# A change to a kernel

A Trainium2 kernel in raw Bass. Each change is traced through the code before it is run; then its result is given, and at the end why.

## The inputs

From the reference program:

~~~python
kernel_name = 'mk_gnn_preln_d2_gnn_r8_6b447d'
~~~

The reference program's inputs, by name, type and shape:

~~~text
x: float32 [1250, 512]
src: int32 [40000]
dst: int32 [40000]
edge_type_32: int32 [40000]
edge_weight1: float32 [40000, 1]
L0_gnn_bases: float32 [8, 512, 512]
L0_gnn_w_comp: float32 [32, 8]
L0_gnn_h_bias: float32 [512]
L1_gnn_W: float32 [512, 512]
L1_gnn_b: float32 [512]
~~~

## The kernel

This version passes the check below. Parts that the changes do not touch are left out, as marked.

~~~python
import concourse.bass as bass
from concourse import mybir
from contextlib import ExitStack
def gnn_kernel(nc, x, src, dst, etype, ew, bases, w_comp, h_bias, W1, b1, out):
    f32, bf16, f16 = mybir.dt.float32, mybir.dt.bfloat16, mybir.dt.float16
    i32, u32, u16 = mybir.dt.int32, mybir.dt.uint32, mybir.dt.uint16
    ALU = mybir.AluOpType
    ACT = mybir.ActivationFunctionType
    AX = mybir.AxisListType
    P = 128
    N, D = x.shape
    E = src.shape[0]
    R, NB = w_comp.shape
    FT = D // P
    NT = -(-N // P)
    ROWS = [min(P, N - P * i) for i in range(NT)]
    GD = P // NB
    NG = -(-N // GD)
    TG = P // GD
    NGP = NT * TG
# ... lines 21 to 24 left out
    C0 = -(-T0 // P)
    T0P = T0 + UN
    CW = NT * GD
    EP, EC = 125, E // 125
    assert EP * EC == E
    PAD_DST = float(1 << 20)
    EPS = 1e-5
    PIECE = 256
    PIECES = NB * FT * D // PIECE
    assert PIECES % 2 == 0 and 1 + PIECES // 2 <= SURE
    LEAD = 3
    NPB = 4
    rec_d = nc.dram_tensor("edge_records", [E + P, 4], f32, kind="Internal").ap()
    tab0_d = nc.dram_tensor("rows_layer0", [N, D], f32, kind="Internal").ap()
    cum_d = nc.dram_tensor("running_counts", [T0 + 1, P, CW], u16, kind="Internal").ap()
    parts_d = nc.dram_tensor("bases_parts", [NB, P, 2 * FT * D], f16, kind="Internal").ap()
    wt_d = nc.dram_tensor("w1_transposed", [P, FT * D], f32, kind="Internal").ap()
    ctx = ExitStack()
    with ctx:
        def sb(name, shape, dt):
            return ctx.enter_context(nc.sbuf_tensor(name, shape, dt))
        def sem(name):
            return ctx.enter_context(nc.semaphore(name))
        Z = sb("Z", [P, NG, D], f32)
        gath = sb("gath", [P, UN, D], f32)
        base_ring = gath[:, :, :].rearrange("p k d -> p (k d)").bitcast(f16).rearrange(
            "p (r s f o) -> p r s f o", r=2, s=2, f=FT)
# ... lines 52 to 57 left out
        whole = chunk_data[:, 0:FT * D].rearrange("p (h n) -> p h n", h=2)
        raw = chunk_data[:, 0:(TG + 1) * CW].bitcast(u16).rearrange("p (r g c) -> p r g c", r=2, c=CW)
        w1t = chunk_data[:, FT * D:2 * FT * D].bitcast(f16).rearrange("p (s f o) -> p s f o", s=2, f=FT)
        gained = chunk_data[:, 2 * FT * D:2 * FT * D + NT * P // 2].bitcast(u16).rearrange("p (a d) -> p a d", a=NT)
        slots = sb("slots", [1, T0P], i32)
        ends = sb("ends", [1, NGP + 1], i32)
# ... lines 64 to 69 left out
        b1_t = snap[:, :, :, :].rearrange("p h k c -> p (h k c)").bitcast(f32)[:, 0:D]
        iota_b = sb("iota_b", [P, CW], bf16)
        ident = sb("ident", [P, P], f32)
        iota_f = sb("iota_f", [P, P], f32)
        ones = sb("ones", [P, P], f32)
        part_f = sb("part_f", [P, 1], f32)
# ... lines 76 to 78 left out
        mv = sb("mv", [P, NT, 2], f32)
        rstd = sb("rstd", [P, NT], f32)
        nmr = sb("nmr", [P, NT], f32)
        eps_t = sb("eps_t", [P, 1], f32)
# ... lines 83 to 91 left out
        SC_BASE, SC_W, SC_U, NSC = NGP, NGP + 1, NGP + 2, NGP + 3
# ... lines 93 to 96 left out
        scale, unscale = scale_i[:, :].bitcast(f32), unscale_i[:, :].bitcast(f32)
        m_g = sb("m_g", [P, TG], f32)
        unscale_g = bound[:, 0:NGP]
        unscale_n = sb("unscale_n", [P, NT], f32)
# ... lines 101 to 113 stand in the diff
            late_at[0] += words(dt, n)
            assert late_at[0] <= NG * D
            return flat[:, a:late_at[0]].bitcast(dt)
        x_sb = early(f32, NT * D).rearrange("p (t d) -> p t d", t=NT)
        w_sb = early(f32, FT * D).rearrange("p (c i) -> p c i", c=FT)
        wt_sb = early(f32, FT * D).rearrange("p (f o) -> p f o", f=FT)
        iota_i = early(i32, CW)
        e_src, e_dst, e_typ, e_nxt = (early(i32, EC)[0:EP, :] for _ in range(4))
        e_wt = early(f32, EC)[0:EP, :]
        rec = early(f32, EC * 4)[0:EP, :].rearrange("p (c k) -> p c k", k=4)
        past = early(f32, 4)
        viol = early(f32, EC)[0:EP, :]
        viol_s = early(f32, 1)[0:EP, :]
        t_i = early(i32, EC)[0:EP, :]
        ga, gb = (early(bf16, EC)[0:EP, :] for _ in range(2))
        flat_ga, flat_gb = (early(bf16, n * EC)[0:EP, :] for n in (NT, TG))
        oh_ga, oh_gb = (a.rearrange("p (a c) -> p a c", c=EC) for a in (flat_ga, flat_gb))
        pm_i = early(i32, 4)
        pm_f = early(f32, 4)
        squares = early(f32, FT * D)
        b_row = early(f32, D)[0:1, :]
        m_j, m_a = (early(f32, n) for n in (TG, NT))
# ... lines 136 to 144 stand in the diff
        so_rec = early(f32, 4)[0:EP, :]
        so_dst = early(i32, 1)[0:EP, :]
        so_grp = early(f32, 1)[0:EP, :]
        so_oh = early(f32, NGP)[0:EP, :]
        so_prod = early(f32, NGP)[0:EP, :]
        so_posf = early(f32, 1)[0:EP, :]
# ... lines 151 to 160 stand in the diff
        MID_AT = -(-late_at[0] // D) * D
        late_at[0] = MID_AT
        offs = late(u32, C0)
        gsc = late(f32, C0)
        padr = late(f32, C0 * P * 4).rearrange("p (c e k) -> p c e k", c=C0, k=4)
        blk_i = late(i32, 1)
        part_of = late(u32, T0P)
        tile_of = late(f32, T0P)
        outside = late(f32, T0P)
        blk = late(f32, 1)
        wc = late(f32, NB)
        wbm = late(f32, 4)
        wblk = late(f32, 4 * NB).rearrange("p (t b) -> p t b", t=4)
        PS = ctx.enter_context(nc.psum_tensor("PS", [P, 8, D], f32))
        iota_ps = PS[:, 7, 0:GD]
# ... lines 176 to 178 left out
        s_xin = sem("s_xin")
        s_win = sem("s_win")
# ... lines 181 to 185 left out
        s_ident = sem("s_ident")
# ... lines 187 to 189 left out
        s_cnt = sem("s_cnt")
        s_flag = sem("s_flag")
        s_deg = sem("s_deg")
        s_deg_sqrt = sem("s_deg_sqrt")
# ... lines 194 to 199 stand in the diff
        s_sq0 = sem("s_sq0")
        s_sq_zero = sem("s_sq_zero")
        s_piece = sem("s_piece")
        s_brow = sem("s_brow")
# ... lines 204 to 217 left out
        s_tb = sem("s_tb")
        s_oht = sem("s_oht")
        s_types = sem("s_types")
        s_look = sem("s_look")
        s_adx = sem("s_adx")
        s_val = sem("s_val")
        s_wparts = sem("s_wparts")
        s_stat0 = sem("s_stat0")
        s_sd0 = sem("s_sd0")
        s_nmr0 = sem("s_nmr0")
        s_h0 = sem("s_h0")
        s_tab0 = sem("s_tab0")
        s_wtr = sem("s_wtr")
        s_wev = sem("s_wev")
        s_wt_out = sem("s_wt_out")
        s_zero_src = sem("s_zero_src")
        s_zero_dma = sem("s_zero_dma")
# ... lines 235 to 284 left out
        s_out = sem("s_out")
        PASSES = [list(range(i, min(i + 4, NT))) for i in range(0, NT, 4)]
        GROUPS = [list(range(TG * i, min(TG * (i + 1), NG))) for i in range(NT)]
# ... lines 288 to 296 stand in the diff
        def counts_of(j, s=0):
            home = Z[:, TG * (j // 2) + SLOT_H:TG * (j // 2) + TG, :].rearrange("p s d -> p (s d)").bitcast(f16)
            at = NT * P * (2 * (j % 2) + s)
            return home[:, at:at + NT * P].rearrange("p (a d) -> p a d", a=NT)
        def parts(i, k, s):
            return nslot(i, k).bitcast(f16)[:, D * s:D * (s + 1)]
        def zparts(g, s):
            return Z[:, g, :].bitcast(f16)[:, D * s:D * (s + 1)]
# ... lines 305 to 324 left out
        def kept(p, c):
            tiles, ops = PASSES[p], []
            if all(r == P for r in (ROWS[i] for i in tiles)):
                there = Z[:, TG * tiles[0]:TG * (tiles[-1] + 1), :].rearrange("p (t s) d -> p t (s d)", s=TG)
                at = D * SLOT_XT + P * c
                return [(there[:, :, at:at + P], PS[:, c, 0:P * len(tiles)].rearrange("p (t n) -> p t n", n=P))]
            for k, i in enumerate(tiles):
                ops.append((nslot(i, SLOT_XT)[:, P * c:P * c + ROWS[i]], PS[:, c, P * k:P * k + ROWS[i]]))
# ... lines 333 to 338 left out
        def _(sp):
# ... lines 340 to 342 left out
            sp.dma_start(e_nxt[EP - 1:EP, 0:EC - 1], dst[1 + (EP - 1) * EC:E].rearrange("(p c) -> p c", p=1)).then_inc(s_edges, 16)
# ... lines 344 to 346 left out
            full = N // P
            sp.dma_start(x_sb[:, 0:full, :], x[0:full * P, :].rearrange("(t p) d -> p t d", p=P)).then_inc(s_xin, 16)
            sp.dma_start(x_sb[0:ROWS[-1], full, :], x[full * P:N, :]).then_inc(s_xin, 16)
            for t in range(4):
                sp.dma_start(wc[R * t:R * (t + 1), :], w_comp[:, :]).then_inc(s_wc, 16)
            sp.dma_start(w_sb, W1.rearrange("(c p) i -> p c i", p=P)).then_inc(s_win, 16)
            sp.dma_start(b_row, b1.rearrange("(p d) -> p d", p=1)).then_inc(s_brow, 16)
            sp.wait_ge(s_rec, 5)
# ... lines 355 to 366 stand in the diff
            sp.wait_ge(s_zero_src, 1)
            sp.dma_start(cum_d[0, :, :], snap[:, 0, 0, :]).then_inc(s_zero_dma, 16)
            def zero(a, b):
# ... lines 370 to 380 stand in the diff
                    if n is not None:
                        if h or not isinstance(n, int):
                            sp.wait_ge(s_sq, n + h)
# ... lines 384 to 409 left out
            def load_whole(n):
                for h in range(2):
# ... lines 412 to 414 left out
                    if n < NB:
                        sp.dma_start(there.rearrange("p (f o) -> p f o", o=D),
                                     bases[n, P * FT // 2 * h:P * FT // 2 * (h + 1), :].rearrange("(f p) o -> p f o", p=P)
                                     ).then_inc(s_whole[h], 16)
                    else:
                        sp.dma_start(there, wt_d[:, FT * D // 2 * h:FT * D // 2 * (h + 1)]).then_inc(s_whole[h], 16)
# ... lines 421 to 425 left out
            sp.dma_start(hb_t, h_bias.rearrange("(p d) -> p d", p=1).to_broadcast([P, D])).then_inc(s_bias, 16)
            sp.dma_start(b1_t, b1.rearrange("(p d) -> p d", p=1).to_broadcast([P, D])).then_inc(s_bias, 16)
# ... lines 428 to 442 left out
            for p, tiles in enumerate(PASSES):
                for b in range(NB if p else 0):
                    sp.wait_ge(s_base_used, n - 1)
                    if b == 1:
                        for i in PASSES[p - 1]:
                            sp.dma_start(nslot(i, SLOT_X)[0:ROWS[i], :], x[P * i:P * i + ROWS[i], :]).then_inc(s_xre[i], 16)
# ... lines 449 to 460 left out
            for i in PASSES[-1]:
                sp.dma_start(nslot(i, SLOT_X)[0:ROWS[i], :], x[P * i:P * i + ROWS[i], :]).then_inc(s_xre[i], 16)
            for i in range(NT):
                sp.wait_ge(s_res, i + 1)
                sp.dma_start(out[P * i:P * i + ROWS[i], :], nslot(i, SLOT_X1)[0:ROWS[i], :]).then_inc(s_out, 16)
            sp.wait_ge(s_out, 16 * NT)
        @block.gpsimd
        def _(pool):
# ... lines 469 to 473 left out
            pool.wait_ge(s_ident, 1)
            nc.gpsimd.tensor_copy(expand, ident[:, :].unsqueeze(2).to_broadcast([P, P, R])).then_inc(s_expand, 1)
# ... lines 476 to 486 left out
            pool.wait_ge(s_offs, 1)
            for c in range(C0):
                pool.indirect_dma_start(
                    out=padr[:, c, :, :].rearrange("p e k -> p (e k)"), out_offset=None, in_=rec_d[:, :],
# ... lines 491 to 498 stand in the diff
                h = k // HALF
                if k % HALF == 0:
                    pool.wait_ge(s_staged, h + 1 if i is None else i * 2 + (h + 1))
                if i is not None:
                    pool.wait_ge(s_mm, (i - 1) * UN + (k + 1))
                    pool.nop(nofuse=True)
                pool.indirect_dma_start(
# ... lines 506 to 511 stand in the diff
                for k in range(UN):
                    gather(k, i)
            bodies = bodies_of(pool)
# ... lines 515 to 519 left out
            for i in range(NT):
                xs = nslot(i, SLOT_X)[0:ROWS[i], :]
                pool.wait_ge(s_xre[i], 16)
                nc.gpsimd.tensor_tensor(xs, xs, hb_t[0:ROWS[i], :], ALU.add).then_inc(s_xb, 1)
        @block.scalar
        def _(act):
# ... lines 526 to 531 stand in the diff
            act.wait_ge(s_win, 16)
            for k, a, r in ((SQ_EW, e_wt, EP), (SQ_WC, wc, P), (SQ_W, w_sb.rearrange("p c i -> p (c i)"), P), (SQ_B, b_row, 1)):
# ... lines 534 to 566 stand in the diff
                for k in range(UN):
                    h = k // HALF
                    if k or i is not None:
                        act.wait_ge(s_counted, t0 + k)
# ... lines 571 to 574 left out
                    nc.scalar.copy(snap[:, h, k % HALF, :], PS[:, 6, 0:CW]).then_inc(s_snap, 1)
                    if k % HALF == 1:
                        for q in range(HALF * h, HALF * h + HALF):
                            act.wait_ge(s_gathered[q], before + 16)
                        nc.scalar.copy(stage[:, h, :], src0[:, bass.ds(t0 + (UN + HALF * h), HALF)]).then_inc(s_staged, 1)
# ... lines 580 to 594 left out
            def back(g):
                act.wait_ge(s_zt, g + 1)
                nc.scalar.activation(zparts(g, 0), PS[:, zbank(g), :], ACT.Copy, scale=scale[:, g:g + 1]).then_inc(s_zhi, 1)
            def split(n):
                for h in range(2):
                    act.wait_ge(s_whole[h], 16 * (n + 1))
                    if n < NB:
# ... lines 602 to 604 left out
                        there, col = base_ring[:, n % 2, 0, FT // 2 * h:FT // 2 * (h + 1), :], SC_BASE
                    else:
                        there, col = w1t[:, 0, FT // 2 * h:FT // 2 * (h + 1), :], SC_W
                    nc.scalar.activation(there.rearrange("p f o -> p (f o)"), whole[:, h, :], ACT.Copy,
                                         scale=scale[:, col:col + 1]).then_inc(s_whi, 1)
            def keep(p):
                act.wait_ge(s_base_used, NB * (p + 1))
                for c in range(1, FT, 2):
                    for there, here in kept(p, c):
                        last = nc.scalar.activation(there, here, ACT.Copy, scale=unscale[:, SC_BASE:SC_BASE + 1])
                    last.then_inc(s_accfree[1], 1)
            def turned_h(i):
                r = ROWS[i]
                act.wait_ge(s_htr, i + 1)
                nc.scalar.copy(parts(i, SLOT_HT, 0).rearrange("p (f n) -> p f n", f=FT)[:, :, 0:r],
                               PS[:, 6, :].rearrange("p (f n) -> p f n", f=FT)[:, :, 0:r]).then_inc(s_hhi, 1)
            def scaled_u(i):
                r = ROWS[i]
                act.wait_ge(s_ub, i + 1)
                nc.scalar.activation(parts(i, SLOT_U, 0)[0:r, :], nslot(i, SLOT_H)[0:r, :], ACT.Copy,
                                     scale=dis_up[0:r, i:i + 1]).then_inc(s_uhi, 1)
            def normalise(i):
                r = ROWS[i]
                act.wait_ge(s_stat1, i + 1)
                nc.scalar.activation(rstd[0:r, i:i + 1], mv[0:r, i, 1:2], ACT.Sqrt, bias=eps_t[0:r, :]).then_inc(s_sd1, 1)
                act.wait_ge(s_nmr1, i + 1)
                nc.scalar.activation(nslot(i, SLOT_H)[0:r, :], nslot(i, SLOT_X1)[0:r, :], ACT.Relu,
                                     bias=nmr[0:r, i:i + 1], scale=rstd[0:r, i:i + 1]).then_inc(s_h1, 1)
# ... lines 633 to 639 left out
            nc.scalar.activation(dis[:, :], dis[:, :], ACT.Sqrt).then_inc(s_deg_sqrt, 1)
# ... lines 641 to 661 left out
            for i in range(NT):
                r = ROWS[i]
# ... lines 664 to 666 left out
                nc.scalar.activation(gath[0:r, i % UN, :], PS[0:r, FBANK[i], :], ACT.Relu,
                                     scale=dis[0:r, i:i + 1]).then_inc(s_relu, 1)
        @block.vector
        def _(dve):
            v = nc.vector
            chain = [0]
            def link(ins):
                ins.then_inc(s_link, 1)
                chain[0] += 1
                dve.wait_ge(s_link, chain[0])
            v.memset(e_nxt, 1 << 20).then_inc(s_fill, 1)
            v.memset(ones[:, :], 1.0)
            v.memset(eps_t[:, :], EPS)
            v.memset(snap[:, :, :, :], 0).then_inc(s_zero_src, 1)
            v.memset(mv[:, :, :], 0.0)
# ... lines 682 to 686 left out
            link(v.tensor_copy(part_f[:, :], part_i[:, :]))
            v.tensor_scalar(ident[:, :], iota_f[:, :], part_f[:, :], None, ALU.is_equal).then_inc(s_ident, 1)
            v.tensor_copy(iota_ps, iota_f[:, 0:GD])
# ... lines 690 to 692 left out
            v.tensor_scalar(m_j, iota_f[:, 0:TG], pm_f[:, 0:1], None, ALU.is_equal)
            link(v.tensor_scalar(m_a, iota_f[:, 0:NT], pm_f[:, 1:2], None, ALU.is_equal))
            link(v.tensor_scalar(pm_i[:, 2:3], part_i[:, :], 4, None, ALU.logical_shift_right))
            link(v.tensor_copy(pm_f[:, 2:3], pm_i[:, 2:3]))
            v.tensor_scalar(m_g[:, :], iota_f[:, 0:TG], pm_f[:, 2:3], None, ALU.is_equal)
# ... lines 698 to 702 left out
            for a in range(NT):
                v.tensor_scalar(oh_ga[:, a, :], ga, float(a), None, ALU.is_equal).then_inc(s_ohg, 1)
            for b in range(TG):
                v.tensor_scalar(oh_gb[:, b, :], gb, float(b), None, ALU.is_equal).then_inc(s_ohg, 1)
            link(v.tensor_tensor(viol, e_dst, e_nxt, ALU.is_gt))
            link(v.reduce_sum(viol_s, viol, AX.X))
            K = NT * TG
            dve.wait_ge(s_cnt_part, 1)
            link(v.tensor_tensor(tmp_g[0:K], PS[0:K, 0, 0:TG * TG].rearrange("p (b j) -> p b j", j=TG),
                                 m_j[0:K, :].unsqueeze(1).to_broadcast([K, TG, TG]), ALU.mult))
            link(v.reduce_sum(prt_g[0:K, :], tmp_g[0:K], AX.X))
            v.tensor_tensor(exp_g[0:K, :].rearrange("p (a b) -> p a b", a=NT),
                            prt_g[0:K, :].unsqueeze(1).to_broadcast([K, NT, TG]),
                            m_a[0:K, :].unsqueeze(2).to_broadcast([K, NT, TG]), ALU.mult).then_inc(s_exp, 1)
            dve.wait_ge(s_cnt, 1)
            v.tensor_scalar(flag[0:1, :], PS[0:1, 1, NGP:NGP + 1], 1.0, None, ALU.min).then_inc(s_flag, 1)
            link(v.tensor_copy(cnt, PS[:, 1, 0:NGP]))
            v.tensor_tensor(bound[:, 0:NGP], cnt, cnt, ALU.mult)
            def chunks(cnt_, nch_, nch_i_, kend_, dD_, n):
                link(v.tensor_scalar(nch_i_, cnt_, float(P - 1), None, ALU.add))
                link(v.tensor_scalar(nch_i_, nch_i_, 7, None, ALU.logical_shift_right))
                link(v.tensor_copy(nch_, nch_i_))
                v.scalar_tensor_tensor(dD_, nch_, -float(P), cnt_, ALU.mult, ALU.add)
                link(v.tensor_tensor_scan(kend_, ones[:, 0:n], nch_, 0.0, ALU.mult, ALU.add))
            chunks(cnt, nch, nch_i, kend, dD, NGP)
            link(v.tensor_tensor_scan(cum, ones[:, 0:NGP], cnt, 0.0, ALU.mult, ALU.add))
            link(v.tensor_scalar(bodies_t[0:1, :], kend[0:1, NG - 1:NG], float(UN - 1), None, ALU.add))
            v.tensor_scalar(bodies_t[0:1, :], bodies_t[0:1, :], UN.bit_length() - 1, None,
                            ALU.logical_shift_right).then_inc(s_bodies, 1)
# ... lines 732 to 748 stand in the diff
                v.tensor_scalar(tri, iota_f[:, :], part_f[:, :], None, ALU.is_gt)
                dve.wait_ge(s_rec, 5)
                with dve.Fori(0, EC) as j:
                    dve.wait_ge(s_so_out, j * 16)
# ... lines 753 to 760 left out
                    v.tensor_scalar(so_oh, iota_f[0:EP, 0:NGP], so_grp, None, ALU.is_equal).then_inc(s_so_oh, 1)
                    dve.wait_ge(s_so_mm, j + 1)
                    v.tensor_tensor(so_prod, PS[0:EP, 2, 0:NGP], so_oh, ALU.mult).then_inc(s_so_v, 1)
                    v.tensor_tensor(so_next[0:1, :], PS[0:1, 3, 0:NGP], so_next[0:1, :], ALU.add).then_inc(s_so_v, 1)
                    dve.wait_ge(s_so_v, j * 7 + 6)
# ... lines 766 to 777 stand in the diff
            link(v.scalar_tensor_tensor(rel, blk, -float(R), part_f[:, :], ALU.mult, ALU.add))
            link(v.tensor_scalar(wbm, iota_f[:, 0:4], blk, None, ALU.is_equal))
            link(v.tensor_tensor(wblk, wc.unsqueeze(1).to_broadcast([P, 4, NB]),
                                 wbm.unsqueeze(2).to_broadcast([P, 4, NB]), ALU.mult))
            for s in range(3):
                part = wparts[:, s, :].rearrange("p (t b) -> p t b", b=NB)
                if s < 2:
                    link(v.tensor_copy(part, wblk))
# ... lines 786 to 796 stand in the diff
            for c in range(C0):
                v.tensor_copy(typ16[:, c, :], padr[:, c, :, 2]).then_inc(s_ploc, 1)
            for c in range(C0):
# ... lines 800 to 803 left out
                v.tensor_copy(wtT[:, P * c:P * c + P], PS[:, bank, 2 * P:3 * P])
                v.tensor_copy(src0[:, P * c:P * c + n], PS[:, bank, P:P + n]).then_inc(s_pev, 1)
            dve.wait_ge(s_pev, C0)
            link(v.tensor_scalar(part_of, src0, P - 1, None, ALU.bitwise_and))
            link(v.tensor_scalar(negr, part_of, -1.0, None, ALU.mult))
            link(v.tensor_scalar(part_of, src0, 7, None, ALU.logical_shift_right))
            link(v.tensor_copy(tile_of, part_of))
            link(v.tensor_scalar(outside, dloc0, GD - 0.5, 1024.0, ALU.is_gt, ALU.mult))
            link(v.scalar_tensor_tensor(adx, tile_of, float(GD), dloc0, ALU.mult, ALU.add))
            v.tensor_tensor(adx, adx, outside, ALU.add).then_inc(s_adx, 1)
            dve.wait_ge(s_adx, 1)
            def value(q):
                dve.wait_ge(s_look, q + 1)
                v.tensor_tensor(val_v[:, 16 * q:16 * q + 16, :],
                                PS[:, 4 + q % 2, 0:16 * NB].rearrange("p (t b) -> p t b", b=NB),
                                wtT[:, 16 * q:16 * q + 16].unsqueeze(2).to_broadcast([P, 16, NB]),
                                ALU.mult).then_inc(s_val, 1)
            for q in range(VG):
# ... lines 822 to 828 stand in the diff
            def col(tab, t):
                return tab[:, t:t + 1] if isinstance(t, int) else tab[:, bass.ds(t, 1)]
            def select(k, t):
                v.tensor_scalar(oh_ad[:, k % 4, :], iota_b[:, :], col(adx, t), None, ALU.is_equal)
                vals = val[:, t * NB:t * NB + NB] if isinstance(t, int) else val[:, bass.ds(t * NB, NB)]
                v.scalar_tensor_tensor(
                    sel[:, k % 4, :].rearrange("p (b d) -> p b d", b=NB), iota_ps.unsqueeze(1).to_broadcast([P, NB, GD]),
                    col(dloc0, t), vals.unsqueeze(2).to_broadcast([P, NB, GD]), ALU.is_equal, ALU.mult
# ... lines 837 to 842 stand in the diff
                v.tensor_scalar(sq_diag[0:NSQ, :], ident[0:NSQ, 0:NSQ], sq_max[0:NSQ, :], None, ALU.mult).then_inc(s_sqd[n], 1)
                dve.wait_ge(s_sqall[n], 1)
                link(v.tensor_copy(sq_all[:, :], PS[:, 5, 0:NSQ]))
            def powers(a, b):
# ... lines 847 to 849 left out
                link(v.tensor_scalar(he, he, 3.0, None, ALU.add))
                link(v.tensor_scalar(he, he, 1, None, ALU.logical_shift_right))
                v.tensor_scalar(sc, he, -1.0, 127.0 + 79.0, ALU.mult, ALU.add)
                link(v.tensor_scalar(us, he, 127.0 - 79.0, None, ALU.add))
                v.tensor_scalar(sc, sc, 23, None, ALU.logical_shift_left)
                link(v.tensor_scalar(us, us, 23, None, ALU.logical_shift_left))
            HH = 1.001 * D
            largest(0)
            link(v.tensor_scalar(sq_max[:, :], sq_all[:, SQ_EW:SQ_EW + 1], sq_all[:, SQ_WC:SQ_WC + 1], HH, ALU.mult, ALU.mult))
            link(v.tensor_scalar(bound[:, 0:NGP], bound[:, 0:NGP], sq_max[:, :], None, ALU.mult))
            powers(0, NGP)
            link(v.tensor_tensor(unscale_g[:, :].rearrange("p (i j) -> p i j", j=TG),
# ... lines 862 to 868 stand in the diff
                for k in range(UN):
                    if k or i is not None:
                        dve.wait_ge(s_counted, t0 + k)
                    select(k + LEAD, t0 + (k + LEAD))
                    if k == 0:
                        row = nc.values_load_multi_w_load_instructions(
                            slots[0:1, bass.ds(t0, UN)], engines=bass.OrderedEngineSet([dve.engine]),
                            min_val=0, max_val=NG - 1,
                            skip_runtime_bounds_check_because="the table's values are clamped to the last slot")[1]
# ... lines 878 to 881 left out
                    v.tensor_tensor(z, z, PS[:, k % NPB, :], ALU.add).then_inc(s_added, 1)
# ... lines 883 to 889 left out
            def matrices():
                v.tensor_reduce(sq[:, SQ_BASE:SQ_BASE + 1], sq_piece[:, :], AX.X, ALU.max).then_inc(s_base_sq, 1)
# ... lines 892 to 894 left out
                link(v.scalar_tensor_tensor(bound[:, SC_U:SC_U + 1], sq_all[:, SQ_W:SQ_W + 1], HH, sq_all[:, SQ_B:SQ_B + 1],
                                            ALU.mult, ALU.add))
                link(v.tensor_scalar(bound[:, SC_U:SC_U + 1], bound[:, SC_U:SC_U + 1], 2.0, None, ALU.mult))
                powers(NGP, NSC)
                v.memset(sq_max[:, :], 0.0).then_inc(s_scale[1], 1)
            def back(g):
                dve.wait_ge(s_zhi, g + 1)
                v.scalar_tensor_tensor(zparts(g, 1), PS[:, zbank(g), :], scale[:, g:g + 1], zparts(g, 0),
                                       ALU.mult, ALU.subtract).then_inc(s_zlo, 1)
            def split(n):
                ring, col = (base_ring[:, n % 2], SC_BASE) if n < NB else (w1t, SC_W)
                for h in range(2):
                    dve.wait_ge(s_whi, 2 * n + h + 1)
                    hi, lo = (ring[:, s, FT // 2 * h:FT // 2 * (h + 1), :].rearrange("p f o -> p (f o)") for s in range(2))
                    v.scalar_tensor_tensor(lo, whole[:, h, :], scale[:, col:col + 1], hi, ALU.mult, ALU.subtract
                                           ).then_inc(s_wlo, 1)
            def keep(p):
                dve.wait_ge(s_base_used, NB * (p + 1))
                for c in range(0, FT, 2):
                    for there, here in kept(p, c):
                        last = v.tensor_scalar(there, here, unscale[:, SC_BASE:SC_BASE + 1], None, ALU.mult)
                    last.then_inc(s_accfree[0], 1)
            def moments(i):
                r = ROWS[i]
# ... lines 919 to 921 left out
                v.scalar_tensor_tensor(x1, PS[0:r, 6, :], unscale_n[0:r, i:i + 1], nslot(i, SLOT_X)[0:r, :],
                                       ALU.mult, ALU.add).then_inc(s_x1, 1)
# ... lines 924 to 926 left out
                v.bn_aggr(mv[0:r, i, :], stats[0:r, :]).then_inc(s_stat1, 1)
                dve.wait_ge(s_sd1, i + 1)
                v.reciprocal(rstd[0:r, i:i + 1], rstd[0:r, i:i + 1]).then_inc(s_rcp1, 1)
                dve.wait_ge(s_rcp1, i + 1)
                v.scalar_tensor_tensor(nmr[0:r, i:i + 1], mv[0:r, i, 0:1], -1.0, rstd[0:r, i:i + 1],
                                       ALU.mult, ALU.mult).then_inc(s_nmr1, 1)
            def turned_h(i):
                r = ROWS[i]
                hi, lo = (parts(i, SLOT_HT, s).rearrange("p (f n) -> p f n", f=FT)[:, :, 0:r] for s in range(2))
                dve.wait_ge(s_hhi, i + 1)
                v.tensor_tensor(lo, PS[:, 6, :].rearrange("p (f n) -> p f n", f=FT)[:, :, 0:r], hi,
                                ALU.subtract).then_inc(s_hlo, 1)
            def add_b(i):
                r = ROWS[i]
                dve.wait_ge(s_u, i + 1)
                v.scalar_tensor_tensor(nslot(i, SLOT_H)[0:r, :], PS[0:r, 7, :], unscale[0:r, SC_W:SC_W + 1], b1_t[0:r, :],
                                       ALU.mult, ALU.add).then_inc(s_ub, 1)
            def scale_u(i):
                r = ROWS[i]
                dve.wait_ge(s_uhi, i + 1)
                v.scalar_tensor_tensor(parts(i, SLOT_U, 1)[0:r, :], nslot(i, SLOT_H)[0:r, :], dis_up[0:r, i:i + 1],
                                       parts(i, SLOT_U, 0)[0:r, :], ALU.mult, ALU.subtract).then_inc(s_uev, 1)
            def counts(j):
                n = len(GROUPS[j])
                dve.wait_ge(s_raw[j % 2], raw_done(j))
                def gain(there):
                    return v.tensor_tensor(there[:, :, 0:GD * n].rearrange("p a (g d) -> p g a d", g=n),
                                           raw[:, j % 2, 1:n + 1, :].rearrange("p g (a d) -> p g a d", a=NT),
                                           raw[:, j % 2, 0:n, :].rearrange("p g (a d) -> p g a d", a=NT),
                                           ALU.subtract)
                def own(s):
                    there = counts_of(j, s)[:, j, 0:GD * n]
                    v.tensor_tensor(there, there, ident[:, 0:GD * n], ALU.add).then_inc(s_counts, 1)
                gain(counts_of(j)).then_inc(s_split, 1)
                with dve.If(big > 0):
# ... lines 962 to 964 left out
                    v.tensor_tensor(counts_of(j, 1)[:, :, 0:GD * n], gained[:, :, 0:GD * n], counts_of(j)[:, :, 0:GD * n],
                                    ALU.subtract).then_inc(s_rest, 1)
# ... lines 967 to 978 left out
            link(v.tensor_reduce(sq_max[:, :], PS[:, 6, 0:CW], AX.X, ALU.max))
            link(v.reduce_sum(dis[:, :], PS[:, 6, 0:CW].rearrange("p (a d) -> p a d", a=NT), AX.X))
            v.tensor_scalar(dis[:, :], dis[:, :], 1.0, None, ALU.add).then_inc(s_deg, 1)
            dve.wait_ge(s_deg_sqrt, 1)
            link(v.reciprocal(dis[:, :], dis[:, :]))
            link(v.tensor_scalar(dis_up[:, :], dis[:, :], scale[:, SC_U:SC_U + 1], None, ALU.mult))
            v.tensor_scalar(dis[:, :], dis[:, :], unscale[:, SC_U:SC_U + 1], None, ALU.mult).then_inc(s_dis, 1)
            dve.wait_ge(s_big_t, 1)
            link(v.tensor_reduce(sq_diag[0:1, 0:1], PS[0:1, 7, 0:P], AX.X, ALU.max))
# ... lines 988 to 1015 left out
            for i in range(NT):
                r = ROWS[i]
                x1 = nslot(i, SLOT_X1)[0:r, :]
                dve.wait_ge(s_relu, i + 1)
                v.tensor_tensor(x1, gath[0:r, i % UN, :], x1, ALU.add).then_inc(s_res, 1)
        @block.tensor
        def _(pe):
            mm, tr = nc.tensor.matmul, nc.tensor.transpose
            pe.wait_ge(s_ohg, NT + TG)
            K = NT * TG
            for j in range(EC // TG):
                st = EC // TG
                last = mm(PS[0:K, 0, 0:TG * TG], flat_ga[:, j::st], flat_gb[:, j::st], start=(j == 0), stop=(j == st - 1))
            last.then_inc(s_cnt_part, 1)
# ... lines 1030 to 1035 stand in the diff
                with pe.Fori(0, EC) as j:
                    pe.wait_ge(s_so_oh, j + 1)
# ... lines 1038 to 1055 stand in the diff
                if c >= 2:
                    pe.wait_ge(s_pev, c - 1)
                for at, field in enumerate((1, 0, 3)):
                    last = tr(PS[:, 2 + c % 2, P * at:P * (at + 1)], padr[:, c, :, field], ident[:, :])
                last.then_inc(s_ptr, 1)
            pe.wait_ge(s_pev, C0)
# ... lines 1062 to 1072 stand in the diff
                pe.wait_ge(s_oht, q + 1)
                if q >= 2:
                    pe.wait_ge(s_val, q - 1)
                for j in range(4):
                    for s in range(3):
                        last = mm(PS[:, 4 + q % 2, 4 * NB * j:4 * NB * (j + 1)], oh_t[:, q % 2, P * j:P * (j + 1)],
# ... lines 1079 to 1087 stand in the diff
                    pe.wait_ge(s_gathered[k], 16)
                    pe.wait_ge(s_selected, k + 1)
                    if k >= NPB:
                        pe.wait_ge(s_added, k - NPB + 1)
# ... lines 1092 to 1095 left out
                mm(PS[:, k % NPB, :], sel[:, k % 4, :], gath[:, k, :], start=True, stop=True).then_inc(s_mm, 1)
# ... lines 1097 to 1104 left out
                mm(PS[:, 6, 0:CW], oh_r[:, k % 4, :], oh_ad[:, k % 4, :], start=first, stop=True,
                   skip_group_check=not first).then_inc(s_counted, 1)
            pe.wait_ge(s_val, VG)
            def largest(n):
                tr(PS[0:NSQ, 4, 0:P], sq[:, :], ident[:, :]).then_inc(s_sqt[n], 1)
                pe.wait_ge(s_sqd[n], 1)
                mm(PS[:, 5, 0:NSQ], ones[0:NSQ, :], sq_diag[0:NSQ, :], start=True, stop=True).then_inc(s_sqall[n], 1)
# ... lines 1112 to 1123 left out
            def turn(g):
                if zbank_before(g):
                    pe.wait_ge(s_zlo, zbank_before(g))
                for f in range(FT):
                    last = tr(PS[:, zbank(g), P * f:P * (f + 1)], Z[:, g, P * f:P * (f + 1)], ident[:, :])
                last.then_inc(s_zt, 1)
            def turn_x(i):
                r = ROWS[i]
# ... lines 1132 to 1136 left out
                for f in range(FT):
                    last = tr(PS[0:r, 6, P * f:P * (f + 1)], nslot(i, SLOT_XT)[:, P * f:P * f + r], ident[:, :])
                last.then_inc(s_xtr, 1)
            def turn_h(i):
                r = ROWS[i]
                pe.wait_ge(s_h1, i + 1)
                for f in range(FT):
                    last = tr(PS[:, 6, P * f:P * f + r], nslot(i, SLOT_H)[0:r, P * f:P * (f + 1)], ident[0:r, 0:r])
                last.then_inc(s_htr, 1)
            def project(i):
                r = ROWS[i]
# ... lines 1148 to 1152 left out
                for f in range(FT):
                    for s, q in ((0, 0), (0, 1), (1, 0)):
                        last = mm(PS[0:r, 7, :], parts(i, SLOT_HT, s)[:, P * f:P * f + r], w1t[:, q, f, :],
                                  start=(f == s == q == 0), stop=(f == FT - 1 and s == 1))
                last.then_inc(s_u, 1)
# ... lines 1158 to 1164 left out
            tr(PS[0:1, 7, 0:P], sq_max[:, :], ident[:, :]).then_inc(s_big_t, 1)
# ... lines 1166 to 1168 left out
            for p, tiles in enumerate(PASSES):
# ... lines 1170 to 1172 left out
                for b in range(NB):
# ... lines 1174 to 1177 left out
                    for c in range(FT):
                        if p and b == 0:
                            pe.wait_ge(s_accfree[c % 2], 2 * (p - 1) + c // 2 + 1)
                        for f in range(FT):
                            at = P * f + GD * b
                            for s, q in ((0, 0), (0, 1), (1, 0)):
                                zs = Z[:, gs[0]:gs[-1] + 1, :].rearrange("p g d -> p (g d)").bitcast(f16).rearrange(
                                    "p (g n) -> p g n", n=2 * D)[:, :, D * q + at:D * q + at + GD]
                                last = mm(PS[:, c, 0:nodes], base_ring[:, n % 2, s, f, P * c:P * (c + 1)], zs,
# ... lines 1187 to 1189 left out
                    last.then_inc(s_base_used, 1)
# ... lines 1191 to 1251 left out
~~~

## The check

Each version is built for the chip and then run in the instruction-level simulator with its race detector on. The run must end, and the outputs must be finite and agree with the reference within bounds. A version can fail by a data race, a semaphore race, a deadlock, NaN or inf, wrong values, a read of memory that it has not written, or a refusal by the build. The simulator fills memory that was never written with NaN and refuses most reads of bytes that still belong to an earlier tile.

## Change 1, to the kernel above

~~~diff
--- before.py
+++ after.py
@@ -101,13 +101,14 @@
         dis_up = sb("dis_up", [P, NT], f32)
         bodies_t = sb("bodies_t", [1, 1], i32)
         flat = Z[:, :, :].rearrange("p g d -> p (g d)")
-        early_at, late_at = [0], [64 * D]
+        LATE_AT = 60 * D
+        early_at, late_at = [0], [LATE_AT]
         def words(dt, n):
             return n if dt in (f32, i32, u32) else -(-n // 2)
         def early(dt, n):
             a = early_at[0]
             early_at[0] += words(dt, n)
-            assert early_at[0] <= 64 * D
+            assert early_at[0] <= LATE_AT
             return flat[:, a:early_at[0]].bitcast(dt)
         def late(dt, n):
             a = late_at[0]
@@ -136,9 +137,10 @@
         tmp_g = early(f32, TG * TG).rearrange("p (b j) -> p b j", b=TG)
         prt_g = early(f32, TG)
         exp_g = early(f32, NGP)
-        cnt, cum, nch, kend, dD, le, junk = (early(f32, NGP) for _ in range(7))
+        cnt, cum, nch, kend, dD = (early(f32, NGP) for _ in range(5))
+        le, junk = (early(f32, C0 * NGP).rearrange("p (c g) -> p c g", c=C0) for _ in range(2))
         nch_i = early(i32, NGP)
-        tt = early(f32, 1)
+        tt = early(f32, C0)
         gt = early(f32, C0)
         oacc = early(f32, C0)
         tri = early(f32, P)
@@ -151,10 +153,12 @@
         so_pos = early(u32, 1)[0:EP, :]
         so_next = early(f32, NGP)
         EARLY_END = early_at[0]
-        wtT = late(f32, C0 * P)
         typ16 = late(bf16, C0 * P).rearrange("p (c e) -> p c e", c=C0)
         expand = late(bf16, P * R).rearrange("p (t r) -> p t r", r=R)
-        types_b = late(bf16, 2 * 4 * P).rearrange("p (s c) -> p s c", s=2)
+        LOOK_AT = -(-late_at[0] // D) * D
+        late_at[0] = LOOK_AT
+        wtT = late(f32, C0 * P)
+        types_b = late(bf16, 3 * 4 * P).rearrange("p (s c) -> p s c", s=3)
         oh_t = late(bf16, 2 * 4 * P).rearrange("p (s c) -> p s c", s=2)
         rel = late(f32, 1)
         wparts = late(bf16, 3 * 4 * NB).rearrange("p (s n) -> p s n", s=3)
@@ -194,6 +198,7 @@
         s_dis = sem("s_dis")
         s_bodies = sem("s_bodies")
         s_offs = sem("s_offs")
+        s_table = sem("s_table")
         s_slot_ps = sem("s_slot_ps")
         s_slots = sem("s_slots")
         s_sq = sem("s_sq")
@@ -288,9 +293,10 @@
         VG = T0P // 16
         assert VG * 16 == T0P
         HALF = UN // 2
-        LATE_AT = 64 * D
+        XEARLY = 6
+        LN_AT = NT - XEARLY + 1
         ZPOOL = -(-EARLY_END // D) * D
-        ZDMA = ZPOOL // D * 5 // 8 * D
+        ZDMA = (NT + 2 * FT) * D
         SLOT_X1, SLOT_U, SLOT_H, SLOT_HT, SLOT_X, SLOT_XT = range(6)
         def nslot(i, k):
             return Z[:, TG * i + k, :]
@@ -355,12 +361,8 @@
             sp.dma_start(rec_d[0:E, :].rearrange("(p c) k -> p (c k)", p=EP),
                          rec.rearrange("p c k -> p (c k)")).then_inc(s_rec_out, 16)
             sp.dma_start(rec_d[E:E + P, :], past).then_inc(s_rec_out, 16)
-            sp.wait_ge(s_h0, NT)
-            sp.dma_start(tab0_d[0:full * P, :].rearrange("(t p) d -> p t d", p=P), x_sb[:, 0:full, :]).then_inc(s_tab0, 16)
-            sp.dma_start(tab0_d[full * P:N, :], x_sb[0:ROWS[-1], full, :]).then_inc(s_tab0, 16)
             sp.wait_ge(s_wev, FT)
             sp.dma_start(wt_d[:, :], wt_sb.rearrange("p f o -> p (f o)")).then_inc(s_wt_out, 16)
-            sp.wait_ge(s_tab0, 32)
             sp.wait_ge(s_wt_out, 16)
             sp.wait_ge(s_slots, 1)
             sp.wait_ge(s_sq0, 4)
@@ -370,11 +372,16 @@
                 sp.dma_start(flat[:, a:b].rearrange("p (n d) -> p n d", d=D),
                              snap[:, :, :, :].rearrange("p h k c -> p (h k c)").bitcast(f32)[:, 0:D].unsqueeze(1)
                              .to_broadcast([P, (b - a) // D, D])).then_inc(s_zero_dma, 16)
-            zero(0, ZDMA)
+            zero(NT * D, ZDMA)
             sp.wait_ge(s_adx, 1)
             zero(MID_AT, NG * D)
-            sp.wait_ge(s_val, VG)
-            zero(LATE_AT, MID_AT)
+            sp.wait_ge(s_h0, NT)
+            sp.dma_start(tab0_d[0:full * P, :].rearrange("(t p) d -> p t d", p=P), x_sb[:, 0:full, :]).then_inc(s_tab0, 16)
+            sp.dma_start(tab0_d[full * P:N, :], x_sb[0:ROWS[-1], full, :]).then_inc(s_tab0, 16)
+            sp.wait_ge(s_tab0, 32)
+            zero(0, NT * D)
+            sp.wait_ge(s_tb, VG)
+            zero(LATE_AT, LOOK_AT)
             pieces_d = bases.rearrange("b i o -> (b i o)").rearrange("(n p o) -> n p o", p=P, o=PIECE)
             def send_snaps(i, n=None):
                 for h in range(2):
@@ -491,8 +498,7 @@
                     in_offset=bass.IndirectOffsetOnAxis(ap=offs[:, c:c + 1], axis=0)).then_inc(s_padr, 16)
             nc.gpsimd.memset(flat[:, ZPOOL:LATE_AT], 0.0)
             pool.wait_ge(s_slots, 1)
-            pool.wait_ge(s_tab0, 32)
-            pool.wait_ge(s_wt_out, 16)
+            pool.wait_ge(s_stat0, 1)
             pool.wait_ge(s_sq0, 4)
             nc.gpsimd.memset(flat[:, ZDMA:ZPOOL], 0.0).then_inc(s_zero_pool, 1)
             def gather(k, i=None):
@@ -506,6 +512,7 @@
                     out=gath[:, k, :], out_offset=None, in_=tab0_d[:, :],
                     in_offset=bass.IndirectOffsetOnAxis(ap=stage[:, h, k % HALF:k % HALF + 1], axis=0),
                 ).then_inc(s_gathered[k], 16)
+            pool.wait_ge(s_tab0, 32)
             for k in range(UN):
                 gather(k)
             with pool.Fori(1, SURE) as i:
@@ -526,6 +533,9 @@
             act.wait_ge(s_edges, 96)
             for k, a in enumerate((e_src, e_dst, e_typ, e_wt)):
                 nc.scalar.copy(rec[:, :, k], a).then_inc(s_rec, 1)
+            for f in range(FT):
+                act.wait_ge(s_wtr, f + 1)
+                nc.scalar.copy(wt_sb[:, f, :], PS[:, 5 + f % 2, :]).then_inc(s_wev, 1)
             act.wait_ge(s_sq_zero, 1)
             act.wait_ge(s_brow, 16)
             act.wait_ge(s_wc, 64)
@@ -534,33 +544,33 @@
                 if k:
                     act.wait_ge(s_sq0, k)
                 nc.scalar.activation(squares[0:r, 0:a.shape[1]], a, ACT.Square, accum_out=sq[0:r, k:k + 1]).then_inc(s_sq0, 1)
-            act.wait_ge(s_stat0, 1)
-            nc.scalar.activation(rstd[:, :], mv[:, :, 1], ACT.Sqrt, bias=eps_t[:, :]).then_inc(s_sd0, 1)
-            act.wait_ge(s_nmr0, 1)
-            for i in range(NT):
-                r = ROWS[i]
-                nc.scalar.activation(x_sb[0:r, i, :], x_sb[0:r, i, :], ACT.Relu, bias=nmr[0:r, i:i + 1],
-                                     scale=rstd[0:r, i:i + 1]).then_inc(s_h0, 1)
-            for f in range(FT):
-                act.wait_ge(s_wtr, f + 1)
-                nc.scalar.copy(wt_sb[:, f, :], PS[:, 6, :]).then_inc(s_wev, 1)
-            for q in range(VG):
-                act.wait_ge(s_tb, q + 1)
-                if q >= 2:
-                    act.wait_ge(s_oht, q - 1)
-                nc.scalar.copy(types_b[:, q % 2, :], PS[:, 2 + q % 2, :]).then_inc(s_types, 1)
             def rows(t, k):
                 bias = negr[:, t:t + 1] if isinstance(t, int) else negr[:, bass.ds(t, 1)]
                 nc.scalar.activation(dist_r[:, k % 2, :], iota_f[:, :], ACT.Abs, bias=bias, scale=1.0).then_inc(s_dist, 1)
                 act.wait_ge(s_dist, t + 1)
                 nc.scalar.activation(oh_r[:, k % 4, :], dist_r[:, k % 2, :], ACT.Relu, bias=1.0, scale=-1.0).then_inc(s_rows, 1)
+            def table_rows():
+                act.wait_ge(s_stat0, 1)
+                nc.scalar.activation(rstd[:, :], mv[:, :, 1], ACT.Sqrt, bias=eps_t[:, :]).then_inc(s_sd0, 1)
+                act.wait_ge(s_nmr0, 1)
+                for i in range(NT):
+                    r = ROWS[i]
+                    nc.scalar.activation(x_sb[0:r, i, :], x_sb[0:r, i, :], ACT.Relu, bias=nmr[0:r, i:i + 1],
+                                         scale=rstd[0:r, i:i + 1]).then_inc(s_h0, 1)
             act.wait_ge(s_pev, C0)
             for h in range(2):
                 nc.scalar.copy(stage[:, h, :], src0[:, HALF * h:HALF * h + HALF]).then_inc(s_staged, 1)
             act.wait_ge(s_adx, 1)
             for t in range(LEAD):
                 rows(t, t)
-            act.wait_ge(s_zero_dma, 16 * 4)
+            for q in range(VG):
+                if q == LN_AT:
+                    table_rows()
+                act.wait_ge(s_tb, q + 1)
+                if q >= 3:
+                    act.wait_ge(s_oht, q - 2)
+                nc.scalar.copy(types_b[:, q % 3, :], PS[:, q % 4, :]).then_inc(s_types, 1)
+            act.wait_ge(s_zero_dma, 16 * 5)
             def copies(i=None, n=None):
                 t0 = 0 if i is None else i * UN
                 before = 0 if i is None else i * 16
@@ -732,17 +742,18 @@
             v.memset(ends[0:1, 0:1], 0)
             v.tensor_copy(ends[0:1, 1:NGP + 1], kend[0:1, :])
             for c in range(C0):
-                col = slice(c, c + 1)
-                link(v.tensor_scalar(tt, part_f[:, :], float(P * c), None, ALU.add))
-                link(v.tensor_scalar(le, kend, tt, None, ALU.is_le))
-                v.reduce_sum(gt[:, col], le, AX.X)
-                link(v.tensor_tensor(junk, le, dD, ALU.mult))
-                link(v.reduce_sum(oacc[:, col], junk, AX.X))
-                link(v.scalar_tensor_tensor(oacc[:, col], tt, float(P), oacc[:, col], ALU.mult, ALU.add))
-                v.tensor_scalar(offs[:, col], oacc[:, col], float(E), None, ALU.min)
-                link(v.tensor_scalar(gt[:, col], gt[:, col], float(NG - 1), None, ALU.min))
-                link(v.tensor_scalar(gsc[:, col], gt[:, col], float(GD), None, ALU.mult))
-            v.tensor_tensor(so_next[0:1, :], cum[0:1, :], cnt[0:1, :], ALU.subtract).then_inc(s_offs, 1)
+                last = v.tensor_scalar(tt[:, c:c + 1], part_f[:, :], float(P * c), None, ALU.add)
+            link(last)
+            link(v.tensor_tensor(le, kend.unsqueeze(1).to_broadcast([P, C0, NGP]),
+                                 tt.unsqueeze(2).to_broadcast([P, C0, NGP]), ALU.is_le))
+            v.reduce_sum(gt, le, AX.X)
+            link(v.tensor_tensor(junk, le, dD.unsqueeze(1).to_broadcast([P, C0, NGP]), ALU.mult))
+            link(v.reduce_sum(oacc, junk, AX.X))
+            link(v.scalar_tensor_tensor(oacc, tt, float(P), oacc, ALU.mult, ALU.add))
+            v.tensor_scalar(offs, oacc, float(E), None, ALU.min).then_inc(s_offs, 1)
+            link(v.tensor_scalar(gt, gt, float(NG - 1), None, ALU.min))
+            v.tensor_scalar(gsc, gt, float(GD), None, ALU.mult)
+            v.tensor_tensor(so_next[0:1, :], cum[0:1, :], cnt[0:1, :], ALU.subtract).then_inc(s_table, 1)
             dve.wait_ge(s_flag, 1)
             unsorted = dve.value_load(flag[0:1, 0:1], min_val=0, max_val=1)
             with dve.If(unsorted > 0):
@@ -766,12 +777,12 @@
                     v.reduce_sum(so_posf, so_prod, AX.X).then_inc(s_so_v, 1)
                     dve.wait_ge(s_so_v, j * 7 + 7)
                     v.tensor_copy(so_pos, so_posf).then_inc(s_so_pos, 1)
-            dve.wait_ge(s_xin, 32)
-            for i in range(NT):
+            def moments0(i):
                 r = ROWS[i]
                 link(v.bn_stats(stats[0:r, :], x_sb[0:r, i, :]))
                 link(v.bn_aggr(mv[0:r, i, :], stats[0:r, :]))
-            v.memset(tt, 0.0).then_inc(s_stat0, 1)
+                if i == NT - 1:
+                    v.memset(tt, 0.0).then_inc(s_stat0, 1)
             dve.wait_ge(s_wc, 64)
             link(v.tensor_scalar(blk_i, part_i[:, :], 5, None, ALU.logical_shift_right))
             link(v.tensor_copy(blk, blk_i))
@@ -786,11 +797,11 @@
                     link(v.tensor_tensor(wblk, wblk, part, ALU.subtract))
                 else:
                     v.tensor_copy(part, wblk).then_inc(s_wparts, 1)
-            dve.wait_ge(s_sd0, 1)
-            link(v.reciprocal(rstd[:, :], rstd[:, :]))
-            v.scalar_tensor_tensor(nmr[:, :], mv[:, :, 0], -1.0, rstd[:, :], ALU.mult, ALU.mult).then_inc(s_nmr0, 1)
             dve.wait_ge(s_slot_ps, 1)
             v.tensor_copy(slots[0:1, :], PS[0:1, 2, 0:T0P]).then_inc(s_slots, 1)
+            dve.wait_ge(s_xin, 32)
+            for i in range(XEARLY):
+                moments0(i)
             dve.wait_ge(s_padr, 16 * C0)
             for c in range(C0):
                 v.tensor_scalar(padr[:, c, :, 1], padr[:, c, :, 1], gsc[:, c:c + 1], None, ALU.subtract).then_inc(s_ploc, 1)
@@ -822,7 +833,13 @@
                 dve.wait_ge(s_types, q + 1)
                 if q >= 2:
                     dve.wait_ge(s_look, q - 1)
-                v.tensor_scalar(oh_t[:, q % 2, :], types_b[:, q % 2, :], rel, None, ALU.is_equal).then_inc(s_oht, 1)
+                v.tensor_scalar(oh_t[:, q % 2, :], types_b[:, q % 3, :], rel, None, ALU.is_equal).then_inc(s_oht, 1)
+                if q + XEARLY < NT:
+                    moments0(q + XEARLY)
+                if q == LN_AT:
+                    dve.wait_ge(s_sd0, 1)
+                    link(v.reciprocal(rstd[:, :], rstd[:, :]))
+                    v.scalar_tensor_tensor(nmr[:, :], mv[:, :, 0], -1.0, rstd[:, :], ALU.mult, ALU.mult).then_inc(s_nmr0, 1)
                 if q >= 1:
                     value(q - 1)
             value(VG - 1)
@@ -837,6 +854,8 @@
                     ).then_inc(s_selected, 1)
             for t in range(LEAD):
                 select(t, t)
+            dve.wait_ge(s_val, VG)
+            v.memset(flat[:, LOOK_AT:MID_AT], 0.0)
             def largest(n):
                 dve.wait_ge(s_sqt[n], 1)
                 link(v.tensor_reduce(sq_max[0:NSQ, :], PS[0:NSQ, 4, 0:P], AX.X, ALU.max))
@@ -862,7 +881,7 @@
                                  unscale[:, 0:NGP].rearrange("p (i j) -> p i j", j=TG),
                                  m_g[:, :].unsqueeze(1).to_broadcast([P, NT, TG]), ALU.mult))
             v.reduce_sum(unscale_n[:, :], unscale_g[:, :].rearrange("p (i j) -> p i j", j=TG), AX.X).then_inc(s_scale[0], 1)
-            dve.wait_ge(s_zero_dma, 16 * 4)
+            dve.wait_ge(s_zero_dma, 16 * 5)
             dve.wait_ge(s_zero_pool, 1)
             def sums(i=None):
                 t0 = 0 if i is None else i * UN
@@ -1030,6 +1049,14 @@
             pe.wait_ge(s_exp, 1)
             mm(PS[:, 1, 0:NGP], ones[0:K, :], exp_g[0:K, :], start=True, stop=True)
             mm(PS[:, 1, NGP:NGP + 1], ones[0:EP, :], viol_s, start=True, stop=True).then_inc(s_cnt, 1)
+            pe.wait_ge(s_win, 16)
+            pe.wait_ge(s_ident, 1)
+            for f in range(FT):
+                if f >= 2:
+                    pe.wait_ge(s_wev, f - 1)
+                for c in range(FT):
+                    last = tr(PS[:, 5 + f % 2, P * c:P * (c + 1)], w_sb[:, c, P * f:P * (f + 1)], ident[:, :])
+                last.then_inc(s_wtr, 1)
             pe.wait_ge(s_flag, 1)
             unsorted = pe.value_load(flag[0:1, 0:1], min_val=0, max_val=1)
             with pe.If(unsorted > 0):
@@ -1038,18 +1065,10 @@
                     mm(PS[0:EP, 2, 0:NGP], tri[0:EP, 0:EP], so_oh, start=True, stop=False)
                     mm(PS[0:EP, 2, 0:NGP], ones[0:1, 0:EP], so_next[0:1, :], start=False, stop=True)
                     mm(PS[0:1, 3, 0:NGP], ones[0:EP, 0:1], so_oh, start=True, stop=True).then_inc(s_so_mm, 1)
-            pe.wait_ge(s_offs, 1)
+            pe.wait_ge(s_table, 1)
             for c in range(C0):
                 last = mm(PS[0:1, 2, P * c:P * (c + 1)], gt[:, c:c + 1], ident[:, :], start=True, stop=True)
             last.then_inc(s_slot_ps, 1)
-            pe.wait_ge(s_win, 16)
-            pe.wait_ge(s_ident, 1)
-            for f in range(FT):
-                if f:
-                    pe.wait_ge(s_wev, f)
-                for c in range(FT):
-                    last = tr(PS[:, 6, P * c:P * (c + 1)], w_sb[:, c, P * f:P * (f + 1)], ident[:, :])
-                last.then_inc(s_wtr, 1)
             pe.wait_ge(s_slots, 1)
             pe.wait_ge(s_ploc, 2 * C0)
             for c in range(C0):
@@ -1062,11 +1081,11 @@
             pe.wait_ge(s_expand, 1)
             pe.wait_ge(s_wparts, 1)
             def types(q):
-                if q >= 2:
-                    pe.wait_ge(s_types, q - 1)
+                if q >= 4:
+                    pe.wait_ge(s_types, q - 3)
                 for j in range(4):
                     t = (16 * q + 4 * j) % P
-                    last = mm(PS[:, 2 + q % 2, P * j:P * (j + 1)], expand[:, t:t + 4, :], typ16[:, 16 * q // P, :],
+                    last = mm(PS[:, q % 4, P * j:P * (j + 1)], expand[:, t:t + 4, :], typ16[:, 16 * q // P, :],
                               start=True, stop=True)
                 last.then_inc(s_tb, 1)
             def lookup(q):
@@ -1079,9 +1098,10 @@
                                   wparts[:, s, :], start=(s == 0), stop=(s == 2))
                 last.then_inc(s_look, 1)
             types(0)
+            types(1)
             for q in range(VG):
-                if q + 1 < VG:
-                    types(q + 1)
+                if q + 2 < VG:
+                    types(q + 2)
                 lookup(q)
             def chunk(k, i=None):
                 if i is None:
~~~

### Trace

1. Hunks in order.
   - Layout: `LATE_AT` becomes 60*D. `le` and `junk` grow to C0*NGP words each, and `tt` to C0. `wtT` moves behind the new `LOOK_AT`, and `types_b` gets three slots.
   - Names: `s_table`, `XEARLY = 6`, `LN_AT = NT - XEARLY + 1`, and `ZDMA = (NT + 2*FT)*D`.
   - SP: the `tab0_d` stores move behind `s_adx`. The zero DMAs become (NT*D, ZDMA), (MID_AT, NG*D), (0, NT*D) and (LATE_AT, LOOK_AT).
   - Pool: the memset of ZDMA:ZPOOL waits on `s_stat0`. The `s_tab0` wait moves to just before the gathers.
   - ACT: the W1 evacuations move ahead, using banks 5 and 6. `table_rows()` moves inside the type-copy loop, and the copies read banks q%4.
   - DVE: the chunk table is batched. `moments0` is split across the kernel, and the reciprocal and `nmr` move into the value loop. LOOK_AT:MID_AT gets a memset.
   - PE: the W1 transposes come earlier, `types` uses four banks and runs two ahead, and `s_table` replaces `s_offs`.

2. Layout. `x_sb`, `w_sb` and `wt_sb` are the first three `early` regions: words 0 to NT*D, then FT*D, then FT*D. `ZDMA` is exactly the end of `wt_sb`. The growth of `le` and `junk` is 2*(C0-1)*NGP words, guarded by `assert early_at[0] <= LATE_AT`. T0 comes from a left-out line, so the full sum cannot be formed. `LATE_AT` is now set before its first use, and nothing in the hunks redefines it.

3. Batched table. Each `tt` column has a separate write, and `link(last)` waits on the last of them. DVE is strict FIFO, and the last column's completion follows the others. `le`, `junk` and `oacc` are each linked before their reader. `reduce_sum(gt, ...)` is followed by linked operations before `gt` is read. The shapes [P, C0, NGP] match the broadcasts, and the reduction over X yields [P, C0]. `offs` now signals Pool directly. `gsc` is unlinked, but the next instruction carries `s_table`. PE waits on it and returns `s_slot_ps`, which DVE awaits before using `gsc`. Closed.

4. W1 transposes. For f=0 and f=1, banks 5 and 6 need no wait. For f=2, bank 5 needs `s_wev >= 1`, which is the copy of f=0. For f=3, bank 6 needs `s_wev >= 2`. Could lookup(1), which writes bank 5, meet the copy of f=2? It waits `s_oht >= 2`, which follows `s_types >= 2`, which ACT gives after all the W1 copies. ACT is strict FIFO per the Trainium skill's PSUM page, so this closes.

5. `types` banks. types(0) and types(1) now write banks 0 and 1. DVE read those banks for `tmp_g`, `flag` and `cnt`, all before `s_table`, which PE has waited on. Banks 2 and 3 follow `s_pev >= C0`. From q=4, `s_types >= q-3` is the copy of q-4, the same bank.

6. `types_b` slots. ACT writes q%3, and for q=3 it waits `s_oht >= 1`, the comparison of q=0. DVE reads q%3 after `s_types >= q+1`. `oh_t` q%2 is rewritten only after `s_look >= q-1`. The steady cycle moves. For q=0, PE issues types 0, 1 and 2, ACT copies, DVE compares, and PE looks up.

7. Layer-norm handoff inside the loops: do both engines meet at `LN_AT` in compatible order? DVE runs `moments0(0..5)` before the loop and `moments0(q+6)` at trip q. The last, NT-1, falls at q = NT-7, where `s_stat0` is given. Writing L = LN_AT = NT-5, that is trip L-2, so ACT's `act.wait_ge(s_stat0, 1)` at trip L can be met.

8. Counts at trip L on ACT. Trips 0 to L-1 have each done one `.then_inc(s_types, 1)`, so `s_types` = L. Trip L starts with `if q == LN_AT: table_rows()`, ahead of that trip's copy. It issues the Sqrt with `s_sd0`, then blocks in `act.wait_ge(s_nmr0, 1)`. The copy that would make `s_types` L+1 comes after it in ACT's stream.

9. Trip L on DVE. The trip starts with `dve.wait_ge(s_types, q + 1)`, so it needs L+1. Only after it come the `oh_t` comparison, `dve.wait_ge(s_sd0, 1)`, the reciprocal, and the `nmr` instruction with `.then_inc(s_nmr0, 1)`. The value is L, so DVE blocks there. With NT = 10, L = 5. ACT has given five increments and waits for `s_nmr0`; DVE waits for the sixth.

10. Can anything else break the cycle? The old `s_nmr0` increment before the slot copy is removed. The printed increment of `s_types` is the loop copy alone. PE's two-ahead `types` feeds only `s_tb`, which neither blocked engine waits for at this point. The extra `types_b` slot does not help either, since the missing event is ACT's copy of trip L itself. The cycle is ACT on `s_nmr0`, DVE on `s_types`.

11. Does it depend on L being reached? VG rests on left-out T0. If L were at or beyond VG, `table_rows()` would never run, `s_h0` would never reach NT, and SP would wait for ever at `sp.wait_ge(s_h0, NT)`. Both cases end in a hang.

12. Earlier faults. The SP zero of NT*D to ZDMA waits on `s_wt_out`, `s_slots` and `s_sq0 >= 4`, which cover the readers of `w_sb` and `wt_sb`. The Pool memset of ZDMA:ZPOOL waits on `s_stat0`. That is given by the memset of `tt` inside that region, after the table work. The (0, NT*D) zero waits on `s_tab0 >= 32`. The (LATE_AT, LOOK_AT) zero waits on `s_tb >= VG`, after PE's last read of `typ16` and `expand`. No race appears before trip L.

13. Weighing. The layout, bank and slot changes close. The handoff at trip `LN_AT` is a two-engine cycle on every schedule, reached before the gathers begin. The forecast is a deadlock: ACT holds at `s_nmr0`, DVE at `s_types`, and SP, Pool and PE stall behind them.

Verdict before the run: it deadlocks (chance of passing: 3 in 100).

### Result

The version deadlocked.

~~~text
DeadlockException: Deadlock detected!
simulate(): machine quiescent with 15 timeline(s) still parked — deadlock:
  Core 0: ACT waits for DVE, DVE waits for ACT.
  The program has branches, so an instruction said to be still to come may never run.
  Core 0: ACT is stuck at I-1321 (Activation, kernel.py:558): s_nmr0 (Sem158) is 0 and must be >= 1. DVE I-2585 (TensorScal
~~~

## Trying a fix

Steps 8 to 10 already found this fault. The message puts ACT at I-1321, an Activation at line 558, with `s_nmr0` at 0 and needing 1. DVE's own entry is cut off. A fix: DVE can answer `s_sd0` at trip `LN_AT - 1`, after the last moments.

~~~diff
--- before.py
+++ after.py
@@ -837,5 +837,5 @@
                 if q + XEARLY < NT:
                     moments0(q + XEARLY)
-                if q == LN_AT:
+                if q == LN_AT - 1:
                     dve.wait_ge(s_sd0, 1)
                     link(v.reciprocal(rstd[:, :], rstd[:, :]))
~~~

At DVE's trip L-1, with L for `LN_AT`, only L type copies are needed, and ACT gives these before `table_rows()`. `s_stat0` came at trip L-2, so the Sqrt can run and raise `s_sd0`. PE's `types(L - 1)` and ACT's copy L-1 need only earlier DVE trips. The zero count is 1 + 4 increments, matching 16 * 5. The remaining risk is a race over recycled Z regions or banks that the deadlock hid, partly in left-out lines. Chance of passing: 86 in 100.

The patched version passed the check.

The run confirms that with the `nmr` block at trip `LN_AT - 1` the kernel ends with right values and no race reported; the patched version was not run on a chip. The patch cures the fault and keeps every part of the change; DVE only answers one trip earlier. By the printed code, another place to mend is ACT: `table_rows()` after the trip's type copy; no run tried it. The new zero memsets and bank reuse passed together, and no run tested one alone.

## Why change 1 failed

The deciding rule is in the code: waits and instructions of one engine are met in stream order, so an increment that stands behind a wait cannot come before that wait is met; here each engine's wait needed an increment that stood behind the other's. The earlier passing kernel was protected because ACT finished layer norm before any types copy, and DVE gave `s_nmr0` before its lookup loop. The same cycle of semaphores would hang a chip; not run there.

The trace in hindsight. The forecast was right, and by the true cause. Steps 8 and 9 decided it, and they hold; step 7's count of the last `moments0` at trip L-2 holds too, and it is what lets the patched version answer at trip L-1.

The result settles step 11's doubt: ACT stopped on `s_nmr0`, so `LN_AT` was reached and is below VG. Steps 2 and 11 rested on left-out T0. Step 12 left out the new DVE memset of `LOOK_AT:MID_AT`, which follows `dve.wait_ge(s_val, VG)`; the patched version, which keeps it, passed the simulator.

To carry over. When a two-way handoff between two engines is moved into loops that already exchange a per-trip semaphore, write both streams around the insertion trip and check that the reply does not stand behind a wait for an increment that itself stands behind the wait for the reply.
